# A change to a kernel

A Trainium2 kernel in raw Bass. Each change is traced through the code before it is run; then its result is given, and at the end why.

## The inputs

The reference program's inputs, by name, type and shape:

~~~text
L0_attn_a_hidden_states: float32 [8, 512, 128]
L0_attn_a_Wq: float32 [128, 128]
L0_attn_a_Wk: float32 [128, 128]
L0_attn_a_Wv: float32 [128, 128]
L0_attn_a_Wg: float32 [128, 128]
L0_attn_a_Wo: float32 [128, 128]
L0_attn_a_sk_w1: float32 [128, 16]
L0_attn_a_sk_w2: float32 [16, 256]
L0_attn_a_sk_b2: float32 [256]
L0_attn_a_sv_w1: float32 [128, 16]
L0_attn_a_sv_w2: float32 [16, 256]
L0_attn_a_sv_b2: float32 [256]
L0_attn_a_gnorm_w: float32 [32]
L0_attn_b_wq: float32 [128, 128]
L0_attn_b_wk: float32 [128, 128]
L0_attn_b_wv: float32 [128, 128]
L0_attn_b_wo: float32 [128, 128]
L0_attn_b_pope_bias: float32 [16, 8]
L0_ffn_base_w: float32 [128, 128]
L0_ffn_base_b: float32 [128]
L0_ffn_lora_A: float32 [8, 128, 16]
L0_ffn_lora_B: float32 [8, 16, 128]
L0_ffn_router_w: float32 [8, 128]
L0_ffn_router_b: float32 [8]
L1_attn_a_W_k: float32 [128, 128]
L1_attn_a_W_v: float32 [128, 128]
L1_attn_a_W_o: float32 [128, 128]
L1_attn_b_wq: float32 [128, 128]
L1_attn_b_bq: float32 [128]
L1_attn_b_wk: float32 [128, 128]
L1_attn_b_bk: float32 [128]
L1_attn_b_wv: float32 [128, 128]
L1_attn_b_bv: float32 [128]
L1_attn_b_wo: float32 [128, 128]
L1_attn_b_bo: float32 [128]
L1_attn_b_wfq: float32 [128, 128]
L1_attn_b_bfq: float32 [128]
L1_attn_b_wfg: float32 [128, 128]
L1_attn_b_bfg: float32 [128]
L1_attn_b_up: float32 [16, 1, 8]
L1_attn_b_uz: float32 [16, 1, 8]
L1_ffn_fast_b: float32 [16, 16]
L1_ffn_w_fc: float32 [512, 128]
L1_ffn_w_proj: float32 [128, 512]
L1_ffn_u: float32 [512, 16]
L1_ffn_v: float32 [16, 128]
L1_ffn_gate: float32 []
~~~

## The kernel

This version passes the check below. Parts that the changes do not touch are left out, as marked.

~~~python
import math
from collections import namedtuple
import numpy as np
import concourse.bass as bass
from concourse import mybir
F32 = mybir.dt.float32
BF16 = mybir.dt.bfloat16
ALU = mybir.AluOpType
ACT = mybir.ActivationFunctionType
AX = mybir.AxisListType
P = 128
NB = 8
T = 512
NT = T // P
# ... lines 15 to 17 left out
GH = 4
NG = H // GH
GW = GH * DH
SH = 4
SD = D // SH
SM = 64
LOW = 16
# ... lines 25 to 34 left out
def wait_ge(eng, sem, value):
    if isinstance(value, int) and value <= 0:
        return
    eng.wait_ge(sem, value)
# ... lines 39 to 41 left out
    for sem, value in waits:
# ... lines 43 to 62 left out
    def __init__(self, nc, tag, count, plan, tensors=None, prior=None):
        self.tensors = tensors if tensors is not None else [nc.alloc_psum_tensor(f"{tag}_bank{i}", [P, 512], F32) for i in range(count)]
        self.prior = prior
        self.where = {name: bank for name, bank, _, _ in plan}
        self.readers = {name: readers for name, _, _, readers in plan}
        self.before, last = {}, {}
        uses = sorted((b + lag, k, name, bank, b) for k, (name, bank, lag, _) in enumerate(plan) for b in range(NB))
        for _, _, name, bank, b in uses:
            self.before[name, b] = last.get(bank)
            last[bank] = (name, b)
        self.last = last
    def take(self, pe, name, b):
        if self.before[name, b] is not None:
            earlier, eb = self.before[name, b]
            for sem in self.readers[earlier]:
                pe.wait_ge(sem, eb + 1)
        elif self.prior is not None:
            self.prior(pe, self.where[name])
        return self.tensors[self.where[name]]
    def of(self, name):
        return self.tensors[self.where[name]]
    def after_last(self, pe, bank):
        name, b = self.last[bank]
        for sem in self.readers[name]:
# ... lines 87 to 92 left out
    def __init__(self, nc, regions):
        self.nc, self.regions, self.used = nc, regions, [0] * len(regions)
    def alloc_sbuf_tensor(self, name, shape, dtype):
        size = math.prod(shape[1:]) * (2 if dtype == BF16 else 4) // 4
        room = -(-size // 8) * 8
        i = next(i for i, region in enumerate(self.regions) if self.used[i] + room <= region.shape[1])
        piece = self.regions[i][0:shape[0], self.used[i]:self.used[i] + size]
        self.used[i] += room
        if dtype != F32:
            piece = piece.bitcast(dtype)
        names = "abcd"[:len(shape) - 1]
        return piece.rearrange(f"p ({' '.join(names)}) -> p {' '.join(names)}", **dict(zip(names, shape[1:])))
# ... lines 105 to 109 left out
    def __init__(self, nc, sv, tag, wo, context=None):
        self.sv, self.wo, self.context = sv, wo, context
        self.ctxT = [nc.alloc_sbuf_tensor(f"{tag}_ctxT{u}", [P, T], F32) for u in range(2)]
        self.turned, self.ctxT_ready, self.projected, self.added = [
            nc.alloc_semaphore(f"{tag}_{n}") for n in ("ctx_turned", "ctxT_ready", "ctx_projected", "ctx_added")]
# ... lines 115 to 117 left out
        to = self.banks.take(pe, "ctx", b)
# ... lines 119 to 127 left out
        to = self.banks.take(pe, "out", b)
# ... lines 129 to 135 left out
class Norm:
    KEEP = 3
    def __init__(self, nc, sv, tag, bank, x_ready=None, keep=KEEP, x_loaded=None):
        self.sv, self.bank, self.x_ready, self.KEEP, self.x_loaded = sv, bank, x_ready, keep, x_loaded
        self.xnT_used = None
        sb = nc.alloc_sbuf_tensor
# ... lines 142 to 152 left out
    def of(self, b):
        return self.xnT[b % self.KEEP]
# ... lines 155 to 187 left out
    def turn(self, pe, b):
        pe.wait_ge(self.xn_ready, b + 1)
        to = self.banks.take(pe, self.bank, b)
# ... lines 191 to 197 left out
class Experts:
    def __init__(self, nc, sv, tag, norm):
        self.sv, self.norm = sv, norm
        def sb(name, shape):
            return [nc.alloc_sbuf_tensor(f"{tag}_{name}{u}", shape, F32) for u in range(2)]
        self.logits, self.top, self.less, self.keep = sb("logits", [P, NT, E]), sb("top", [P, NT, 8]), sb("less", [P, NT, E]), sb("keep", [P, NT, E])
        self.expd, self.kept, self.total, self.inv = sb("expd", [P, NT, E]), sb("kept", [P, NT, E]), sb("total", [P, NT]), sb("inv", [P, NT])
        self.weight, self.axw, self.axwT = sb("weight", [P, NT * E]), sb("axw", [P, NT, E * R]), sb("axwT", [P, T])
        (self.routed, self.logits_ready, self.top_ready, self.less_ready, self.exp_ready, self.kept_ready, self.total_ready, self.inv_ready,
         self.weight_ready, self.ax_done, self.axw_ready, self.ax_turned, self.axT_ready, self.lora_done, self.bias_added, self.x_done) = [
            nc.alloc_semaphore(f"{tag}_{n}") for n in
            ("routed", "logits_ready", "top_ready", "less_ready", "exp_ready", "kept_ready", "total_ready", "inv_ready",
             "weight_ready", "ax_done", "axw_ready", "ax_turned", "axT_ready", "lora_done", "bias_added", "x_done")]
        norm.xnT_used = self.lora_done
    def route(self, pe, b):
        pe.wait_ge(self.norm.xnT_ready, b + 1)
        to = self.banks.take(pe, "route", b)
# ... lines 215 to 219 left out
        to = self.banks.take(pe, "ax", b)
# ... lines 221 to 263 left out
    def turn(self, pe, b):
        pe.wait_ge(self.axw_ready, b + 1)
        to = self.banks.take(pe, "axT", b)
# ... lines 267 to 275 left out
        to = self.banks.take(pe, "res", b)
# ... lines 277 to 281 left out
    def bias(self, pool, b):
# ... lines 283 to 285 left out
    def add(self, dve, b):
# ... lines 287 to 290 left out
class SquaredRelu:
    def __init__(self, nc, sv, tag, norm, last_hidden):
        self.sv, self.norm = sv, norm
        self.r = [nc.alloc_sbuf_tensor(f"{tag}_r{u}", [P, NK, T], F32) for u in range(2)]
        self.h_done = [nc.alloc_semaphore(f"{tag}_h_done{k}") for k in range(NK)]
        self.relu_done = [nc.alloc_semaphore(f"{tag}_relu_done{k}") for k in range(NK)]
        self.sq_done = [nc.alloc_semaphore(f"{tag}_sq_done{k}") for k in range(NK)]
        self.o_done, self.x_done = [nc.alloc_semaphore(f"{tag}_{n}") for n in ("o_done", "x_done")]
        norm.xnT_used = self.h_done[last_hidden]
    def hidden(self, pe, b, k):
        pe.wait_ge(self.norm.xnT_ready, b + 1)
        to = self.banks.take(pe, f"h{k}", b)
# ... lines 303 to 314 left out
        to = self.banks.take(pe, "o", b)
# ... lines 316 to 320 left out
    def add(self, dve, b):
# ... lines 322 to 324 left out
class Split:
    def __init__(self, nc, tag, shape, stores=1, copies=2):
        self.STORES, self.COPIES = 16 * stores, copies
        self.parts = [nc.alloc_sbuf_tensor(f"{tag}_parts{u}", [shape[0], 3] + shape[1:], BF16) for u in range(copies)]
        self.rest = [nc.alloc_sbuf_tensor(f"{tag}_rest{u}", shape, F32) for u in range(2)]
        self.hi_ready, self.rest_ready, self.mid_ready, self.lo_ready, self.stored = [
            nc.alloc_semaphore(f"{tag}_{n}") for n in ("hi_ready", "rest_ready", "mid_ready", "lo_ready", "stored")]
# ... lines 332 to 340 left out
    def low(self, dve, b):
        dve.wait_ge(self.mid_ready, b + 1)
        dve.tensor_tensor(self.part(b, 2), self.left(b), self.part(b, 1), ALU.subtract).then_inc(self.lo_ready, 1)
class PrepareDistance:
    ALPHA = float(np.sqrt(2.0 * DH ** -0.5))
    def __init__(self, nc, sv, tag, norm, ps_n, before):
        self.sv, self.norm, self.ps_n, self.before = sv, norm, ps_n, before
        self.split = Split(nc, f"{tag}_q", [P, T])
        self.square = [nc.alloc_sbuf_tensor(f"{tag}_square{u}", [P, T], F32) for u in range(2)]
        self.nsplit = Split(nc, f"{tag}_n", [P, T])
        (self.zeroed, self.q_done, self.v_done, self.square_ready, self.n_done, self.v_ready) = [
            nc.alloc_semaphore(f"{tag}_{n}") for n in ("zeroed", "q_done", "v_done", "square_ready", "n_done", "v_ready")]
        norm.xnT_used = self.v_done
# ... lines 354 to 357 left out
        to = self.banks.take(pe, "q", b)
        pe.matmul(to[:, :], self.sv.l1a_wk[:, :], self.norm.of(b)[:, :], start=True, stop=True).then_inc(self.q_done, 1)
    def value(self, pe, b):
        to = self.banks.take(pe, "v", b)
# ... lines 362 to 398 left out
class PreparePolar:
    def __init__(self, nc, sv, tag, norm, middle, context, ps_qk):
        self.sv, self.norm, self.ps_qk = sv, norm, ps_qk
        sb, sem = nc.alloc_sbuf_tensor, nc.alloc_semaphore
# ... lines 403 to 413 left out
        norm.xnT_used = self.v_done
# ... lines 415 to 419 left out
        pi, angle, sv = 3.1415925, self.angle, self.sv
# ... lines 421 to 445 left out
        to = self.banks.take(pe, "v", b)
# ... lines 447 to 491 left out
class PrepareGated:
    SHARP = float(np.sqrt(2.0) / T)
    def __init__(self, nc, sv, tag, norm, early):
        self.sv, self.norm = sv, norm
        def sb(memory, name, shape=(P, T)):
            return [memory.alloc_sbuf_tensor(f"{tag}_{name}{u}", list(shape), F32) for u in range(2)]
# ... lines 498 to 503 left out
        (self.consts_ready, self.q_done, self.k_done, self.v_done, self.q_ready, self.c_done, self.g_done, self.gb_ready, self.v_ready, self.cT_ready,
         self.z_done, self.p_done, self.ez_ready, self.steep_ready, self.th_ready, self.dist_ready, self.slope_ready, self.curve_ready) = [
            nc.alloc_semaphore(f"{tag}_{n}") for n in
            ("consts_ready", "q_done", "k_done", "v_done", "q_ready", "c_done", "g_done", "gb_ready", "v_ready", "cT_ready",
             "z_done", "p_done", "ez_ready", "steep_ready", "th_ready", "dist_ready", "slope_ready", "curve_ready")]
        norm.xnT_used = self.v_done
# ... lines 510 to 514 left out
        to = self.banks.take(pe, "q", b)
        pe.matmul(to[:, :], self.sv.l1b_w[:, 0, :], self.norm.of(b)[:, :], start=True, stop=True).then_inc(self.q_done, 1)
    def key(self, pe, b):
        to = self.banks.take(pe, "k", b)
        pe.matmul(to[:, :], self.sv.l1b_w[:, 1, :], self.norm.of(b)[:, :], start=True, stop=True).then_inc(self.k_done, 1)
    def value(self, pe, b):
        to = self.banks.take(pe, "v", b)
# ... lines 522 to 555 left out
        to = self.banks.take(pe, "c", b)
# ... lines 557 to 559 left out
        to = self.banks.take(pe, "g", b)
# ... lines 561 to 574 left out
        to = self.banks.take(pe, "z", b)
        pe.matmul(to[:, :], self.sv.l1b_up[:, 1, :], self.cT[b % 2][:, :], start=True, stop=True).then_inc(self.z_done, 1)
    def position(self, pe, b):
        to = self.banks.take(pe, "p", b)
# ... lines 579 to 587 left out
        act.activation(steep, steep, ACT.Square, bias=self.consts[:, 1:2], scale=self.SHARP).then_inc(self.steep_ready, 1)
# ... lines 589 to 595 left out
        act.activation(dist, dist, ACT.Identity, bias=self.sv.gate_center[:, :], scale=-T / 2.0).then_inc(self.dist_ready, 1)
# ... lines 597 to 612 left out
class PolarPhase:
    STEPS = NB + 11
    def __init__(self, nc, sv, tag, early, middle, context, late, psum):
        self.sv = sv
        norm, norm2 = self.norm, self.norm2 = Norm(early, sv, f"{tag}_n", "xnT"), Norm(early, sv, f"{tag}_m", "xnT2")
        ffn = self.ffn = Experts(early, sv, f"{tag}_f", norm)
        prep = self.prep = PreparePolar(late, sv, f"{tag}_p", norm2, middle, context, psum[:, 2:4, :])
        norm2.x_ready = ffn.x_done
        self.place = (4, 7, 5, 6, 0, 1)
        banks = self.banks = Banks(nc, tag, 6, (
            ("res", 4, 3, (ffn.x_done,)), ("xnT2", 1, 4, (norm2.xnT_ready,)), ("v", 5, 4, (prep.v_ready,)), ("route", 2, 1, (ffn.logits_ready,)),
            ("xnT", 0, 0, (norm.xnT_ready,)), ("axT", 1, 2, (ffn.axT_ready,)), ("ax", 3, 1, (ffn.axw_ready,))), tensors=[psum[:, i, :] for i in self.place])
        norm.banks = norm2.banks = ffn.banks = prep.banks = banks
# ... lines 626 to 648 left out
        norm, norm2, ffn, prep = self.norm, self.norm2, self.ffn, self.prep
# ... lines 650 to 664 left out
        norm, norm2, ffn, prep = self.norm, self.norm2, self.ffn, self.prep
# ... lines 666 to 668 left out
        norm, norm2, ffn, prep = self.norm, self.norm2, self.ffn, self.prep
# ... lines 670 to 697 left out
        norm, norm2, ffn, prep = self.norm, self.norm2, self.ffn, self.prep
# ... lines 699 to 702 left out
        norm, norm2, ffn, prep = self.norm, self.norm2, self.ffn, self.prep
# ... lines 704 to 736 left out
        norm, norm2, ffn, prep = self.norm, self.norm2, self.ffn, self.prep
# ... lines 738 to 744 left out
        sv, prep = self.sv, self.prep
        for split, to, places in zip(prep.split, (sv.polar_q, sv.polar_k), (Q_PLACE, K_PLACE)):
# ... lines 747 to 751 left out
class DistancePhase:
    STEPS = NB + 8
    def __init__(self, nc, sv, tag, wo, psum, before):
        self.sv, self.before = sv, before
        out = self.out = OutProjection(nc, sv, f"{tag}_o", wo, before)
        norm, norm2 = self.norm, self.norm2 = Norm(nc, sv, f"{tag}_n", "xnT", out.added), Norm(nc, sv, f"{tag}_m", "xnT2")
        ffn = self.ffn = Experts(nc, sv, f"{tag}_f", norm)
        free = [before.ring_place(use) for use in before.last_uses]
        self.place = (free[0], before.scores[0], free[1], free[2], free[3], before.scores[1], before.scores[2], before.pv_place)
        prep = self.prep = PrepareDistance(nc, sv, f"{tag}_p", norm2, psum[:, self.place[7], :], before)
        norm2.x_ready = ffn.x_done
        banks = self.banks = Banks(nc, tag, 7, (
            ("route", 3, 2, (ffn.logits_ready,)), ("ctx", 0, 0, (out.ctxT_ready,)), ("ax", 4, 2, (ffn.axw_ready,)), ("out", 2, 0, (out.added,)),
            ("v", 6, 5, (prep.v_ready,)), ("xnT", 0, 1, (norm.xnT_ready,)), ("axT", 1, 2, (ffn.axT_ready,)),
            ("q", 5, 4, (prep.square_ready, prep.split.rest_ready)), ("res", 2, 2, (ffn.x_done,)), ("xnT2", 1, 3, (norm2.xnT_ready,))), tensors=[psum[:, i, :] for i in self.place[0:7]], prior=lambda pe, i: before.bank_done(pe, self.place[i]))
        out.banks = norm.banks = norm2.banks = ffn.banks = prep.banks = banks
# ... lines 768 to 781 left out
        out, norm, norm2, ffn, prep = self.out, self.norm, self.norm2, self.ffn, self.prep
# ... lines 783 to 805 left out
        out, norm, norm2, ffn, prep = self.out, self.norm, self.norm2, self.ffn, self.prep
# ... lines 807 to 835 left out
        out, norm, norm2, ffn, prep = self.out, self.norm, self.norm2, self.ffn, self.prep
# ... lines 837 to 862 left out
        out, norm, norm2, ffn, prep = self.out, self.norm, self.norm2, self.ffn, self.prep
# ... lines 864 to 870 left out
        sv, prep = self.sv, self.prep
# ... lines 872 to 875 left out
        sv, prep = self.sv, self.prep
# ... lines 877 to 880 left out
class GatedPhase:
    STEPS = NB + 4
    def __init__(self, nc, sv, tag, wo, early, late, psum):
        self.sv = sv
# ... lines 885 to 887 left out
        norm, norm2 = self.norm, self.norm2 = ffn_norm, Norm(early, sv, f"{tag}_m", "xnT2")
# ... lines 889 to 891 left out
        banks = self.banks = Banks(nc, tag, 8, (
            ("h2", 4, 1, (ffn.relu_done[2],)), ("h0", 2, 1, (ffn.relu_done[0],)), ("h3", 5, 1, (ffn.relu_done[3],)), ("h1", 3, 1, (ffn.relu_done[1],)),
            ("c", 5, 2, (prep.cT_ready,)), ("o", 1, 1, (ffn.x_done,)), ("ctx", 0, 0, (out.ctxT_ready,)), ("out", 1, 0, (out.added,)),
            ("z", 6, 2, (prep.ez_ready,)), ("v", 4, 2, (prep.v_ready,)), ("p", 7, 2, (prep.th_ready,)), ("xnT2", 0, 1, (norm2.xnT_ready,)),
            ("q", 2, 1, (prep.q_ready,)), ("xnT", 0, 0, (norm.xnT_ready,)), ("k", 3, 1, (prep.k_split.rest_ready,)), ("g", 5, 1, (prep.gb_ready,))), tensors=[psum[:, i, :] for i in self.place])
# ... lines 897 to 1034 left out
class LastPhase:
    STEPS = NB + 6
    def __init__(self, nc, sv, tag, wo, bo, to_dram, psum, before):
        self.sv, self.bo, self.to_dram = sv, bo, to_dram
        out = self.out = OutProjection(nc, sv, f"{tag}_o", wo, before)
        norm = self.norm = Norm(nc, sv, f"{tag}_n", "xnT", out.added)
        ffn = self.ffn = SquaredRelu(nc, sv, f"{tag}_f", norm, last_hidden=0)
        self.bo_added, self.stored = nc.alloc_semaphore(f"{tag}_bo_added"), nc.alloc_semaphore(f"{tag}_stored")
        free = [before.ring_place(use) for use in before.last_uses]
        self.place = (free[0], free[2], free[1], before.scores[0], before.scores[1], before.scores[2], before.pv_place, free[3])
        banks = self.banks = Banks(nc, tag, 8, (
            ("h1", 5, 4, (ffn.relu_done[1],)), ("h2", 6, 4, (ffn.relu_done[2],)), ("ctx", 0, 0, (out.ctxT_ready,)), ("xnT", 1, 3, (norm.xnT_ready,)),
            ("h0", 4, 4, (ffn.relu_done[0],)), ("o", 3, 5, (ffn.x_done,)), ("out", 2, 0, (out.added,)), ("h3", 7, 3, (ffn.relu_done[3],))), tensors=[psum[:, i, :] for i in self.place], prior=lambda pe, i: before.bank_done(pe, self.place[i]))
        out.banks = norm.banks = ffn.banks = banks
# ... lines 1049 to 1110 left out
class AttentionBuffers:
    VW = 2 * 16
    SLOTS = NG
    PROBS = 3
    def __init__(self, nc, tag):
        def sb(name, shape, dtype=F32):
            return nc.alloc_sbuf_tensor(f"{tag}_{name}", shape, dtype)
        self.q_stack = [sb(f"q_stack{u}", [P, GH, T], BF16) for u in range(self.SLOTS)]
        self.k_stack = [sb(f"k_stack{u}", [P, GH, T], BF16) for u in range(self.SLOTS)]
        self.v_ones = [sb(f"v_ones{u}", [P, NT, GH, self.VW]) for u in range(2)]
        self.probs = [sb(f"probs{c}", [P, GH, T]) for c in range(self.PROBS)]
        self.ctxT = [sb(f"ctxT{u}", [P, T]) for u in range(2)]
        self.inv = [sb(f"inv{u}", [P, NT, GH, 2]) for u in range(2)]
        self.prepared = nc.alloc_semaphore(f"{tag}_prepared")
# ... lines 1125 to 1129 left out
    def set_up(self, pool):
# ... lines 1131 to 1138 left out
class Attention:
    N = NB * NG
    TILES = GH * NT
    ORDER = [(2 * pair + parity, t) for pair in range(GH // 2) for t in range(NT) for parity in range(2)]
    ONES = float(np.array([0x3F803F80], np.uint32).view(np.float32)[0])
    def __init__(self, nc, sv, tag, buf, psum, places, loads, rows=0, first=0, second=0, fixed=None, before=None):
# ... lines 1145 to 1158 left out
        if self.with_max:
# ... lines 1160 to 1166 stand in the diff
        self.bank_zeroed, self.filled, self.loaded = sem("bank_zeroed"), [sem(f"filled{u}") for u in range(buf.SLOTS)], [sem(f"loaded{u}") for u in range(buf.SLOTS)]
        self.scores_done, self.exp_done, self.pv_done = sem("scores_done"), sem("exp_done"), sem("pv_done")
# ... lines 1169 to 1175 stand in the diff
        for s in range(self.N + self.LAG):
# ... lines 1177 to 1183 stand in the diff
        uses.append(("ctx", self.N - 1))
# ... lines 1185 to 1200 left out
    def load(self, sp, n):
        b, g = divmod(n, NG)
        sp.wait_ge(self.filled[g], self.FILLS)
        wait_ge(sp, self.scores_done, self.UNITS * (n - self.buf.SLOTS + 1))
        for part in self.loads(b, g, self.buf.q_stack[g], self.buf.k_stack[g]):
            for src, dst in part:
# ... lines 1207 to 1217 stand in the diff
                self.max_to_stack(sp, n - 2)
        for n in range(skip, self.N):
# ... lines 1220 to 1222 left out
            if self.with_max:
                self.max_to_stack(sp, n - 2)
# ... lines 1225 to 1231 stand in the diff
        b, g = divmod(n, NG)
        wait_ge(pool, self.pv_done, NT * (n - 1))
        self.before.values_ready(pool, b)
        pool.tensor_copy(self.buf.v_ones[n % 2][:, :, :, 16 * (n % 2):16 * (n % 2) + DH],
                         self.sv.vtok[:, tiles_of(b), g * GW:(g + 1) * GW].rearrange("p t (h d) -> p t h d", h=GH)).then_inc(self.v_copied, 1)
    def split_max(self, pool, n):
        pool.wait_ge(self.bank_free, self.nth["tile", n, self.TILES - 1] + 1)
# ... lines 1239 to 1292 left out
    def turn_max(self, pe, n):
        pe.wait_ge(self.parts_ready, n + 1)
        to = self.bank(pe, ("max", n))[:, :].bitcast(BF16)
        for i in range(2):
            last = pe.transpose(to[0:self.TILES, i * P:(i + 1) * P], self.max_parts[:, i, :], self.sv.ident_bf[:, :])
        last.then_inc(self.bank_full, 1)
    def tensor(self, pe, s):
        n, m, PER = s, s - self.LAG, self.PER
        tiles = self.with_max and n < self.N
# ... lines 1302 to 1308 stand in the diff
                    self.unit(pe, m, PER * c + i)
                    self.unit(pe, m, PER * c + i + 1)
# ... lines 1311 to 1317 stand in the diff
            elif c == 0 and m >= 1:
# ... lines 1319 to 1364 left out
    def fill_odd_key(self, act, u):
        act.activation(self.buf.k_stack[u][0:self.rows, 1:GH:2, :],
                       self.fixed[0:self.rows, 1, :].unsqueeze(1).to_broadcast([self.rows, GH // 2, T]), ACT.Copy).then_inc(self.filled[u], 1)
# ... lines 1368 to 1374 left out
    def reduce_tile(self, dve, n, i):
# ... lines 1376 to 1378 left out
            wait_ge(dve, self.parts_ready, n - 1)
# ... lines 1380 to 1386 stand in the diff
        raw = self.full(dve, ("ctx", m))[:, :].rearrange("p (t h u c) -> p t h u c", t=NT, h=GH, u=2)
        inv = self.buf.inv[m // 2 % 2]
# ... lines 1389 to 1391 left out
        for u in range(2):
            first = (g - 1 + u) * GW
            last = dve.tensor_tensor(self.sv.ctx[:, tiles_of(b), first:first + GW].rearrange("p t (h d) -> p t h d", h=GH),
                                     raw[:, :, :, u, 0:DH], over(inv[:, :, :, u], P, NT, GH, DH), ALU.mult)
# ... lines 1396 to 1399 left out
    def vector_chunk(self, dve, s, c):
# ... lines 1401 to 1407 stand in the diff
        if c == 2 and s - self.LAG >= 1 and (s - self.LAG) % 2 == 0:
            self.normalise(dve, s - self.LAG - 1)
    def vector_end(self, dve):
        if not self.with_max:
# ... lines 1412 to 1425 left out
def split_loads(q, k, b, g, parity, q_stack, k_stack, first_at, second_at):
    rows = q.shape[3]
    own, heads = slice(parity, GH, 2), slice(g * GH + parity, (g + 1) * GH, 2)
    first, second = 64 * parity + first_at, 64 * (1 - parity) + second_at
    def of(parts, i, n):
        return parts[b, heads, i:i + n, :, :].rearrange("h i r t -> (i r) h t")
# ... lines 1432 to 1444 left out
def l1b_loads(sv):
    def loads(b, g, q_stack, k_stack):
        queries, keys = [], []
        for parity in range(2):
# ... lines 1449 to 1453 left out
            queries.append((gates[0:GATE_FIRST], q_stack[first:first + GATE_FIRST, own, :]))
            queries.append((gates[GATE_FIRST:], q_stack[second:second + GATE_SECOND, own, :]))
        return queries, keys
    return loads
# ... lines 1458 to 1464 stand in the diff
            return [nc.alloc_sbuf_tensor(f"{tag}_{name}{u}", shape, F32) for u in range(copies)]
        def sem(name, n=None):
# ... lines 1467 to 1474 stand in the diff
        self.w_sum = [sb("w_sum2_", [P, W2]), sb("w_sum3_", [P, W2])]
        self.products = sb("rope_product", [P, NT, 2 * SH, HALF], 4)
        self.qk = sb("qk", [P, NT, 2 * D])
        self.kT, self.qT = sb("kT", [P, T]), sb("qT", [P, T])
        self.state = [None] + [sb(f"state{t}_", [P, W2 + P]) for t in (1, 2, 3)]
# ... lines 1480 to 1482 left out
        self.top, self.total = sb("top", [P, NT * SH]), sb("total", [P, NT * SH])
        self.pzT = self.zvT
        self.a_masked = sb("a_masked", [P, SH, NT, P])
# ... lines 1486 to 1488 left out
# ... lines 1489 to 1497 stand in the diff
        self.zk_ready, self.rzk_begun, self.newton_half = sem("zk_ready", 2), sem("rzk_begun"), sem("newton_half")
        self.wvT_done, self.wvT_ready, self.scan_done, self.lzv_ready, self.rzv_ready = (
            sem("wvT_done", 2), sem("wvT_ready", 2), sem("scan_done", 2), sem("lzv_ready"), sem("rzv_ready"))
        self.rope_steps, self.rope_ready = sem("rope_steps"), sem("rope_ready")
        self.kT_done, self.qT_done, self.kT_ready, self.qT_ready = sem("kT_done"), sem("qT_done"), sem("kT_ready"), sem("qT_ready")
        self.state_done, self.state_ready = [None] + sem("state_done", 3), [None] + sem("state_ready", 3)
        self.S_done, self.m_ready, self.L_done, self.lg_ready = sem("S_done"), sem("m_ready", SH), sem("L_done", 2), sem("lg_ready", 2)
        self.top_ready, self.less_ready, self.exp_ready, self.total_ready, self.inv_ready, self.p_ready = (
            sem("top_ready"), sem("less_ready"), sem("exp_ready"), sem("total_ready"), sem("inv_ready"), sem("p_ready"))
        self.pT_done, self.pz_ready, self.A_done, self.a_ready = sem("pT_done", 2), sem("pz_ready", 2), sem("A_done"), sem("a_ready", SH)
        self.gT_done, self.g_steps, self.sig_ready, self.gated_ready = sem("gT_done"), sem("g_steps"), sem("sig_ready"), sem("gated_ready")
# ... lines 1509 to 1536 stand in the diff
        pe.matmul(to[:, 0:3 * D], self.norm.of(b)[:, t * P:(t + 1) * P], self.sv.slot_w[:, 0:3 * D], start=True, stop=True).then_inc(self.proj_done[t], 1)
    def qkv_copy(self, act, b, t):
        act.wait_ge(self.proj_done[t], b + 1)
        wait_ge(act, self.o_done, b - 2)
        act.activation(self.qkv[b % 3][:, t, :], self.banks.of(f"proj{t}")[:, 0:3 * D], ACT.Copy).then_inc(self.qkv_ready[t], 1)
# ... lines 1542 to 1562 left out
    def rope(self, pool, b):
# ... lines 1564 to 1573 left out
        wait_ge(pool, self.qT_done, b - 1)
# ... lines 1575 to 1584 stand in the diff
        wait_ge(dve, self.zk_done[t // 2], b - 1)
        wait_ge(dve, self.wvT_done[t // 2], b - 1)
        if t < NT - 1:
            wait_ge(dve, self.state_done[t + 1], b - 1)
            wait_ge(dve, self.sum_ready[1], b - 1)
        dve.tensor_scalar(self.w[b % 2][:, t, :], self.banks.of(f"slot{t}")[:, :], CLAMP, -CLAMP, ALU.min, ALU.max).then_inc(self.clip_done[t], 1)
    def weights(self, act, b, t):
        act.wait_ge(self.clip_done[t], b + 1)
        act.activation(self.w[b % 2][:, t, :], self.w[b % 2][:, t, :], ACT.Exp).then_inc(self.w_ready[t], 1)
    def sum_two(self, pool, b):
        W2, w = self.W2, self.w[b % 2]
# ... lines 1596 to 1599 left out
    def sum_three(self, pool, b):
        W2, w = self.W2, self.w[b % 2]
# ... lines 1602 to 1604 left out
    def key_sums(self, pe, b, i):
        W2, w, sv = self.W2, self.w[b % 2], self.sv
# ... lines 1607 to 1691 left out
    def states(self, pe, b, t):
        W2, w, s = self.W2, self.w[b % 2], t - 1
# ... lines 1694 to 1706 left out
    def scores(self, pe, b):
# ... lines 1708 to 1710 left out
        for t in range(NT):
            for h in range(SH):
                rows = slice(h * SD, (h + 1) * SD)
# ... lines 1714 to 1722 left out
    def slot_logits(self, pe, b, i):
        W2, u = self.W2, b % 2
# ... lines 1725 to 1742 left out
    def scale_logits(self, dve, b, i):
        W2 = self.W2
# ... lines 1745 to 1787 left out
    def attend(self, pe, b):
# ... lines 1789 to 1793 left out
        for t in range(NT):
            for h in range(SH):
                rows, pair = slice(h % 2 * SM, (h % 2 + 1) * SM), h // 2
# ... lines 1797 to 1804 left out
    def outputs(self, pe, b):
        W2, u = self.W2, b % 2
# ... lines 1807 to 1849 left out
    def add(self, dve, b):
# ... lines 1851 to 1853 left out
class FoldWeights:
    NAMES = (("L0_attn_b_wq", "L0_attn_b_wk", "L0_attn_b_wv", "L0_attn_b_wo"), ("L1_attn_a_W_k", "L1_attn_a_W_v", "L1_attn_a_W_o", "L0_ffn_base_w"))
    def __init__(self, nc, sv, tag, slot):
# ... lines 1857 to 1871 left out
        self.loaded, self.turned, self.copied, self.folded, self.kept, self.multiplied, self.low_ready, self.ternary_ready, self.ternary_turned, self.step = [
            nc.alloc_semaphore(f"{tag}_{n}") for n in
# ... lines 1874 to 1936 left out
    def turn(self, pe):
        sv, ident, bank = self.sv, self.sv.ident, self.banks.tensors
# ... lines 1939 to 1990 left out
    def finish(self, dve):
# ... lines 1992 to 1998 left out
        dve.tensor_tensor(sv.ffn1_fc[:, :], bank[0][:, :], self.lowrank, ALU.add)
def slot_phase(nc, sv, tag, a):
    sv.tag = tag
    with nc.cleanup_on_exit():
# ... lines 2003 to 2011 stand in the diff
            ("S0", 0, 1, (slot.m_ready[0],)), ("S1", 1, 1, (slot.m_ready[1],)), ("S2", 2, 1, (slot.m_ready[2],)), ("S3", 3, 1, (slot.m_ready[3],)),
# ... lines 2013 to 2015 left out
# ... lines 2016 to 2022 stand in the diff
        STEPS = range(NB + 3)
        LAST = NB + 1
        for_scalar = [(sv.slot_w[:, i * D:(i + 1) * D], a["L0_attn_a_" + n]) for i, n in enumerate(("Wq", "Wk", "Wv", "Wg"))]
# ... lines 2026 to 2035 stand in the diff
            def _(sp):
# ... lines 2037 to 2043 stand in the diff
                    load_x(b)
                for dst, src in later:
                    sp.dma_start(dst, src).then_inc(folding.loaded, 16)
                sp.wait_ge(folding.loaded, folding.all_loaded)
# ... lines 2048 to 2058 stand in the diff
                        slot.turn_q(pe, b)
# ... lines 2060 to 2085 left out
                    if s == LAST:
                        folding.turn(pe)
                    for b in batch(s, 3):
                        slot.project_out(pe, b)
                    for b in batch(s, 0):
                        slot.project(pe, b, 3)
# ... lines 2092 to 2099 stand in the diff
            def _(act):
# ... lines 2101 to 2107 stand in the diff
                        slot.low_copy(act, b)
# ... lines 2109 to 2142 left out
                    for b in batch(s, 0):
                        slot.qkv_copy(act, b, 3)
# ... lines 2145 to 2158 stand in the diff
                        slot.gate_product(dve, b)
# ... lines 2160 to 2207 left out
                folding.keep(dve)
# ... lines 2209 to 2218 stand in the diff
                slot.set_up_pool(pool)
# ... lines 2220 to 2230 left out
def middle_group(nc, sv):
    with nc.cleanup_on_exit():
        psum = nc.alloc_psum_tensor("m_psum", [P, 8, 512], F32)
        buf = AttentionBuffers(nc, "m")
        late = nc.alloc_sbuf_tensor("m_late", [P, 15744], F32)
# ... lines 2236 to 2351 left out
def last_group(nc, sv, out):
    with nc.cleanup_on_exit():
        psum = nc.alloc_psum_tensor("e_psum", [P, 8, 512], F32)
        buf = AttentionBuffers(nc, "e")
        late = nc.alloc_sbuf_tensor("e_late", [P, 16128], F32)
# ... lines 2357 to 2450 left out
def constants():
    f = np.float32
    rows = np.arange(P)
# ... lines 2454 to 2456 left out
    causal = (rows[:, None] <= rows[None, :]).astype(f)
    slot_mask = np.concatenate([rows[:, None] // SD == np.arange(SH)[None, :], rows[:, None] // SM == np.arange(2)[None, :]], 1).astype(f)
    half = SD // 2
# ... lines 2460 to 2470 left out
    low = off * off % 4
# ... lines 2472 to 2484 left out
def program(nc, a, out):
# ... lines 2486 to 2514 left out
    sv.ffn1_proj = sb("ffn1_proj", [P, NK, D], F32)
# ... lines 2516 to 2523 stand in the diff
    sv.l1b_up = sb("l1b_up", [P, 2, P], F32)
    sv.past = nc.alloc_semaphore("past")
    sv.polar_q = nc.dram_tensor("polar_q", (NB, H, 3, 2 * DH, T), BF16).ap()
    sv.polar_k = nc.dram_tensor("polar_k", (NB, H, 3, 2 * DH, T), BF16).ap()
    sv.dist_parts = nc.dram_tensor("dist_parts", (NB, 3, P, T), BF16).ap()
# ... lines 2529 to 2549 left out
~~~

## The check

Each version is built for the chip and then run in the instruction-level simulator with its race detector on. The run must end, and the outputs must be finite and agree with the reference within bounds. A version can fail by a data race, a semaphore race, a deadlock, NaN or inf, wrong values, a read of memory that it has not written, or a refusal by the build. The simulator fills memory that was never written with NaN and refuses most reads of bytes that still belong to an earlier tile.

## Change 1, to the kernel above

~~~diff
--- before.py
+++ after.py
@@ -1160,7 +1160,6 @@
             self.minus_max = [nc.alloc_sbuf_tensor(f"{tag}_minus_max{u}", [P, self.TILES], F32) for u in range(2)]
             self.max_parts = nc.alloc_sbuf_tensor(f"{tag}_max_parts", [P, 2, self.TILES], BF16)
             self.max_rows = nc.alloc_sbuf_tensor(f"{tag}_max_rows", [self.TILES, 2, P], BF16)
-            self.max_dram = nc.dram_tensor(f"{tag}_max_dram", (2, self.TILES, P), BF16).ap()
         def sem(name):
             return nc.alloc_semaphore(f"{tag}_{name}")
         self.zeroed = sem("zeroed")
@@ -1169,7 +1168,7 @@
         self.v_copied, self.ctxT_ready, self.inv_ready = sem("v_copied"), sem("ctxT_ready"), sem("inv_ready")
         self.bank_full, self.bank_free = sem("bank_full"), sem("bank_free")
         self.hi_ready, self.parts_ready = sem("hi_ready"), sem("parts_ready")
-        self.rows_stored, self.rows_loaded = sem("rows_stored"), sem("rows_loaded")
+        self.rows_loaded = sem("rows_loaded")
         self.LOADS = sum(len(part) for part in loads(0, 0, buf.q_stack[0], buf.k_stack[0]))
         self.FILLS = 3 if fixed is not None else 2
         uses = []
@@ -1177,7 +1176,7 @@
             for c in range(NT):
                 if self.with_max and s < self.N:
                     uses += [("tile", s, 4 * c + i) for i in range(4)]
-                if self.with_max and c == 0 and 1 <= s <= self.N:
+                if self.with_max and c == 1 and 1 <= s <= self.N:
                     uses.append(("max", s - 1))
                 if c == 2 and s - self.LAG >= 1 and (s - self.LAG) % 2 == 0:
                     uses.append(("ctx", s - self.LAG - 1))
@@ -1207,11 +1206,10 @@
                 sp.dma_start(dst, src).then_inc(self.loaded[g], 16)
     def max_to_stack(self, sp, n):
         sp.wait_ge(self.bank_free, self.nth["max", n] + 1)
-        wait_ge(sp, self.rows_loaded, 16 * n)
-        sp.dma_start(self.max_dram.rearrange("i r q -> r i q"), self.max_rows[:, :, :]).then_inc(self.rows_stored, 16)
-        sp.wait_ge(self.rows_stored, 16 * (n + 1))
-        sp.dma_start(self.buf.q_stack[n % self.buf.SLOTS][self.max_at:self.max_at + 2, :, :],
-                     self.max_dram.rearrange("i (h t) q -> i h (t q)", h=GH)).then_inc(self.rows_loaded, 16)
+        wait_ge(sp, self.rows_loaded, 32 * n)
+        for i in range(2):
+            sp.dma_start(self.buf.q_stack[n % self.buf.SLOTS][self.max_at + i:self.max_at + i + 1, :, :].rearrange("o h (t q) -> o (h t) q", q=P),
+                         self.max_rows[:, i, :]).then_inc(self.rows_loaded, 16)
     def sync(self, sp, skip):
         if self.with_max:
             for n in range(2, skip):
@@ -1225,7 +1223,7 @@
         if self.with_max:
             self.max_to_stack(sp, self.N - 2)
             self.max_to_stack(sp, self.N - 1)
-            sp.wait_ge(self.rows_loaded, 16 * self.N)
+            sp.wait_ge(self.rows_loaded, 32 * self.N)
     def fill_query(self, pool, u):
         pool.memset(self.buf.q_stack[u][0:self.rows, :, :].bitcast(F32), 0.0 if self.with_max else self.ONES).then_inc(self.filled[u], 1)
     def copy_v(self, pool, n):
@@ -1302,7 +1300,7 @@
         if n < self.N:
             pe.wait_ge(self.loaded[n % self.buf.SLOTS], 16 * self.LOADS * (n // self.buf.SLOTS + 1))
         if self.with_max and m >= 0:
-            pe.wait_ge(self.rows_loaded, 16 * (m + 1))
+            pe.wait_ge(self.rows_loaded, 32 * (m + 1))
         for c in range(NT):
             for i in range(0, PER, 2):
                 if m >= 0:
@@ -1311,7 +1309,7 @@
                 if tiles and i == 0:
                     for j in range(4):
                         self.tile(pe, n, 4 * c + j)
-            if self.with_max and c == 0 and 1 <= s <= self.N:
+            if self.with_max and c == 1 and 1 <= s <= self.N:
                 self.turn_max(pe, s - 1)
             if c > 0 and m >= 0:
                 self.pv(pe, m, c - 1)
@@ -1380,7 +1378,7 @@
         dve.tensor_reduce(self.minus_max[n % 2][:, k:k + 1], ps[:, :], AX.X, ALU.max, negate=True).then_inc(self.bank_free, 1)
     def evacuate_rows(self, dve, n):
         ps = self.full(dve, ("max", n))
-        wait_ge(dve, self.rows_stored, 16 * n)
+        wait_ge(dve, self.rows_loaded, 32 * n)
         dve.tensor_copy(self.max_rows[:, :, :], ps[:, :].bitcast(BF16)[0:self.TILES, 0:2 * P].rearrange("r (i q) -> r i q", i=2)).then_inc(self.bank_free, 1)
     def normalise(self, dve, m):
         b, g = divmod(m, NG)
@@ -1401,7 +1399,7 @@
         if self.with_max and s < self.N:
             for k in range(4 * c, 4 * c + 4):
                 self.reduce_tile(dve, s, k)
-        if self.with_max and c == 0 and 1 <= s <= self.N:
+        if self.with_max and c == 1 and 1 <= s <= self.N:
             self.evacuate_rows(dve, s - 1)
         if not self.with_max and c == 0 and s >= 1 and s % 2 == 0:
             self.evacuate(dve, s - 1)
@@ -1458,7 +1456,7 @@
 class SlotAttention:
     W2 = SH * SM
     GUARD = 40.0
-    def __init__(self, nc, sv, tag, norm, last_slot):
+    def __init__(self, nc, sv, tag, norm):
         self.sv, self.norm = sv, norm
         W2, HALF = self.W2, SD // 2
         def sb(name, shape, copies=2):
@@ -1467,8 +1465,7 @@
             if n is None:
                 return nc.alloc_semaphore(f"{tag}_{name}")
             return [nc.alloc_semaphore(f"{tag}_{name}{i}") for i in range(n)]
-        self.last_slot = last_slot
-        self.lowT = sb("lowT", [2 * LOW + 1, T])
+        self.lowT = sb("lowT", [P, T])
         self.qkv = sb("qkv", [P, NT, 3 * D], 3)
         self.w = [sv.vtok[:, u * 16:(u + 1) * 16, :].rearrange("p (t n) d -> p t (n d)", t=NT) for u in range(2)]
         self.masked = [sv.ctx[:, u * 16:(u + 1) * 16, :].rearrange("p (h t) q -> p h t q", h=SH) for u in range(2)]
@@ -1489,9 +1486,10 @@
         self.rms = self.o2
         self.state_mask = nc.alloc_sbuf_tensor(f"{tag}_state_mask", [P, W2 + P], F32)
         self.same_head = nc.alloc_sbuf_tensor(f"{tag}_same_head", [P, P], F32)
+        self.low_bias = nc.alloc_sbuf_tensor(f"{tag}_low_bias", [P, 2], F32)
         self.wo = sv.slot_wo
         self.consts = nc.alloc_sbuf_tensor(f"{tag}_consts", [P, 2], F32)
-        self.set_up, self.ones_row, self.low_done, self.lowT_ready = sem("set_up"), sem("ones_row"), sem("low_done"), sem("lowT_ready")
+        self.set_up, self.doubled, self.low_done, self.lowT_ready = sem("set_up"), sem("doubled"), sem("low_done"), sem("lowT_ready")
         self.proj_done, self.qkv_ready = sem("proj_done", NT), sem("qkv_ready", NT)
         self.slot_done, self.clip_done, self.w_ready = sem("slot_done", NT), sem("clip_done", NT), sem("w_ready", NT)
         self.sum_ready, self.zk_done, self.lz_ready, self.rzk_ready = sem("sum_ready", 2), sem("zk_done", 2), sem("lz_ready", 2), sem("rzk_ready")
@@ -1509,28 +1507,33 @@
         self.o_done, self.o2_ready, self.ms_done, self.ln_ready, self.rms_ready = (
             sem("o_done"), sem("o2_ready"), sem("ms_done"), sem("ln_ready"), sem("rms_ready"))
         self.on_ready, self.og_ready, self.out_done, self.x_done = sem("on_ready"), sem("og_ready"), sem("out_done"), sem("x_done")
-    def set_up_rows(self, dve):
-        for u in range(2):
-            last = dve.memset(self.lowT[u][2 * LOW:2 * LOW + 1, :], 1.0)
-        last.then_inc(self.ones_row, 1)
     def set_up_pool(self, pool):
         sv = self.sv
         pool.memset(self.consts[:, 0:1], EPS)
         pool.memset(self.consts[:, 1:2], self.GUARD)
+        pool.tensor_copy(sv.slot_w1[:, 64:128], sv.slot_w1[:, 0:64]).then_inc(self.doubled, 1)
+        pool.wait_ge(self.doubled, 1)
+        pool.tensor_copy(sv.slot_w2[64:128, :], sv.slot_w2[0:64, :]).then_inc(self.doubled, 1)
+        pool.wait_ge(self.doubled, 2)
         pool.tensor_copy(self.state_mask[:, 0:self.W2].rearrange("p (h m) -> p h m", h=SH), over(sv.slot_mask[:, 0:SH], P, SH, SM))
         pool.tensor_copy(self.state_mask[:, self.W2:].rearrange("p (i j d) -> p i j d", i=2, j=2),
                          sv.slot_mask[:, SH:SH + 2].unsqueeze(1).unsqueeze(3).to_broadcast([P, 2, 2, SD]))
         pool.tensor_copy(self.same_head[:, :].rearrange("p (h d) -> p h d", h=SH), over(sv.slot_mask[:, 0:SH], P, SH, SD))
+        pool.tensor_tensor(self.low_bias[:, :], sv.ident[:, LOW:64:32], sv.ident[:, 64 + LOW:128:32], ALU.add).then_inc(self.doubled, 1)
+        pool.wait_ge(self.doubled, 3)
+        pool.tensor_tensor(self.low_bias[:, 0:1], self.low_bias[:, 0:1], self.low_bias[:, 1:2], ALU.add)
         pool.tensor_scalar(self.wo[:, :], sv.slot_wo[:, :], sv.gnorm_col[:, 0:1], None, ALU.mult).then_inc(self.set_up, 1)
     def low(self, pe, b):
         pe.wait_ge(self.norm.xnT_ready, b + 1)
+        pe.wait_ge(self.set_up, 1)
         to = self.banks.take(pe, "low", b)
-        pe.matmul(to[0:2 * LOW, :], self.sv.slot_w1[:, :], self.norm.of(b)[:, :], start=True, stop=True).then_inc(self.low_done, 1)
+        pe.matmul(to[:, :], self.sv.slot_w1[:, :], self.norm.of(b)[:, :], start=True, stop=True).then_inc(self.low_done, 1)
     def low_copy(self, act, b):
         act.wait_ge(self.low_done, b + 1)
-        act.wait_ge(self.ones_row, 1)
-        wait_ge(act, self.slot_done[self.last_slot], b - 1)
-        act.activation(self.lowT[b % 2][0:2 * LOW, :], self.banks.of("low")[0:2 * LOW, :], ACT.Copy).then_inc(self.lowT_ready, 1)
+        act.wait_ge(self.set_up, 1)
+        for t in range(NT):
+            wait_ge(act, self.slot_done[t], b - 1)
+        act.activation(self.lowT[b % 2][:, :], self.banks.of("low")[:, :], ACT.Identity, bias=self.low_bias[:, 0:1]).then_inc(self.lowT_ready, 1)
     def project(self, pe, b, t):
         pe.wait_ge(self.norm.xnT_ready, b + 1)
         to = self.banks.take(pe, f"proj{t}", b)
@@ -1575,10 +1578,17 @@
         wait_ge(pool, self.state_done[3], b - 1)
         pool.tensor_tensor(turned[:, :, :, 0, :], self.products[0][:, :, :, :], self.products[1][:, :, :, :], ALU.subtract)
         pool.tensor_tensor(turned[:, :, :, 1, :], self.products[2][:, :, :, :], self.products[3][:, :, :, :], ALU.add).then_inc(self.rope_ready, 1)
-    def slot(self, pe, b, t):
+    def slots(self, pe, b):
+        W2, lowT, w2 = self.W2, self.lowT[b % 2], self.sv.slot_w2
         pe.wait_ge(self.lowT_ready, b + 1)
-        to = self.banks.take(pe, f"slot{t}", b)
-        pe.matmul(to[:, :], self.lowT[b % 2][:, t * P:(t + 1) * P], self.sv.slot_w2[:, :], start=True, stop=True).then_inc(self.slot_done[t], 1)
+        to = [self.banks.take(pe, f"slot{t}", b) for t in range(NT)]
+        for turn in range(2):
+            for t in range(NT):
+                r = (t + turn) % NT
+                half, rows = r % 2, slice(32 * r, 32 * r + LOW + 1)
+                done = pe.matmul(to[t][:, half * W2:(half + 1) * W2], lowT[rows, t * P:(t + 1) * P], w2[rows, :], start=True, stop=True)
+                if turn == 1:
+                    done.then_inc(self.slot_done[t], 1)
     def clip(self, dve, b, t):
         dve.wait_ge(self.slot_done[t], b + 1)
         wait_ge(dve, self.L_done[t // 2], b - 1)
@@ -2003,9 +2013,10 @@
         constants, memsets, x_loaded = nc.alloc_semaphore(f"{tag}_constants"), nc.alloc_semaphore(f"{tag}_memsets"), [
             nc.alloc_semaphore(f"{tag}_x_loaded{b}") for b in range(NB)]
         norm = Norm(nc, sv, f"{tag}_n", "xnT", keep=2, x_loaded=x_loaded)
-        slot = SlotAttention(nc, sv, tag, norm, last_slot=3)
+        slot = SlotAttention(nc, sv, tag, norm)
         norm.xnT_used = slot.gT_done
         banks = Banks(nc, tag, 8, (
+            ("slot0", 0, 1, (slot.clip_done[0],)), ("slot1", 1, 1, (slot.clip_done[1],)),
             ("slot2", 2, 1, (slot.clip_done[2],)), ("slot3", 3, 1, (slot.clip_done[3],)), ("zk0", 5, 1, (slot.zk_ready[0],)),
             ("state1", 7, 1, (slot.state_ready[1],)), ("kT", 5, 1, (slot.kT_ready,)), ("qT", 6, 1, (slot.qT_ready,)),
             ("state2", 7, 1, (slot.state_ready[2],)),
@@ -2016,7 +2027,7 @@
             ("L1", 6, 1, (slot.lg_ready[1],)), ("L0", 5, 1, (slot.lg_ready[0],)), ("proj1", 1, 0, (slot.qkv_ready[1],)),
             ("o", 4, 2, (slot.on_ready,)), ("proj0", 0, 0, (slot.qkv_ready[0],)), ("wvT1", 6, 1, (slot.wvT_ready[1],)),
             ("ms", 5, 2, (slot.ln_ready,)), ("out", 6, 3, (slot.x_done,)), ("proj3", 3, 0, (slot.qkv_ready[3],)), ("proj2", 2, 0, (slot.qkv_ready[2],)),
-            ("low", 4, 0, (slot.lowT_ready,)), ("gT", 5, 0, (slot.gated_ready,)), ("slot1", 1, 0, (slot.clip_done[1],)), ("slot0", 0, 0, (slot.clip_done[0],))))
+            ("low", 4, 0, (slot.lowT_ready,)), ("gT", 5, 0, (slot.gated_ready,))))
         norm.banks = slot.banks = banks
         folding = FoldWeights(nc, sv, f"{tag}_w", slot)
         later = folding.loads(a)
@@ -2026,10 +2037,10 @@
         for_scalar += [(sv.slot_mask[:, :], a["c_slot_mask"]), (sv.slot_wo[:, :], a["L0_attn_a_Wo"])]
         for_scalar += [(sv.gnorm_col[h * SD:(h + 1) * SD, 0:1], a["L0_attn_a_gnorm_w"].rearrange("(p o) -> p o", o=1)) for h in range(SH)]
         for_sync = [(sv.ident[:, :], a["c_ident"]), (sv.rope[:, :, :], a["c_rope"]),
-                    (sv.slot_w1[:, 0:LOW], a["L0_attn_a_sk_w1"]), (sv.slot_w1[:, LOW:2 * LOW], a["L0_attn_a_sv_w1"]), (sv.causal[:, :], a["c_causal"])]
-        for_sync += [(sv.slot_w2[0:LOW, 0:SH * SM], a["L0_attn_a_sk_w2"]), (sv.slot_w2[LOW:2 * LOW, SH * SM:], a["L0_attn_a_sv_w2"]),
-                     (sv.slot_w2[2 * LOW:2 * LOW + 1, 0:SH * SM], a["L0_attn_a_sk_b2"].rearrange("(o n) -> o n", o=1)),
-                     (sv.slot_w2[2 * LOW:2 * LOW + 1, SH * SM:], a["L0_attn_a_sv_b2"].rearrange("(o n) -> o n", o=1))]
+                    (sv.slot_w1[:, 0:LOW], a["L0_attn_a_sk_w1"]), (sv.slot_w1[:, 32:32 + LOW], a["L0_attn_a_sv_w1"]), (sv.causal[:, :], a["c_causal"])]
+        for_sync += [(sv.slot_w2[0:LOW, :], a["L0_attn_a_sk_w2"]), (sv.slot_w2[32:32 + LOW, :], a["L0_attn_a_sv_w2"]),
+                     (sv.slot_w2[LOW:LOW + 1, :], a["L0_attn_a_sk_b2"].rearrange("(o n) -> o n", o=1)),
+                     (sv.slot_w2[32 + LOW:32 + LOW + 1, :], a["L0_attn_a_sv_b2"].rearrange("(o n) -> o n", o=1))]
         ALL_CONSTANTS = 16 * (len(for_scalar) + len(for_sync))
         with nc.Block() as block:
             @block.sync
@@ -2037,7 +2048,7 @@
                 def load_x(b):
                     sp.dma_start(sv.x[:, b * NT:(b + 1) * NT, :], a["L0_attn_a_hidden_states"][b].rearrange("(t p) d -> p t d", p=P)).then_inc(x_loaded[b], 16)
                 load_x(0)
-                sp.wait_ge(memsets, 1)
+                sp.wait_ge(memsets, 2)
                 for dst, src in for_sync:
                     sp.dma_start(dst, src).then_inc(constants, 16)
                 for b in range(1, NB):
@@ -2048,11 +2059,10 @@
             @block.tensor
             def _(pe):
                 pe.wait_ge(constants, ALL_CONSTANTS)
-                pe.wait_ge(memsets, 3)
+                pe.wait_ge(memsets, 4)
                 for s in STEPS:
                     for b in batch(s, 1):
-                        slot.slot(pe, b, 2)
-                        slot.slot(pe, b, 3)
+                        slot.slots(pe, b)
                         slot.key_sums(pe, b, 0)
                         slot.states(pe, b, 1)
                         slot.turn_k(pe, b)
@@ -2092,8 +2102,6 @@
                         slot.project(pe, b, 2)
                         slot.low(pe, b)
                         slot.gate(pe, b)
-                        slot.slot(pe, b, 1)
-                        slot.slot(pe, b, 0)
                 folding.fold(pe)
                 folding.multiply(pe)
             @block.scalar
@@ -2101,7 +2109,7 @@
                 for dst, src in for_scalar:
                     act.dma_start(dst, src).then_inc(constants, 16)
                 act.preload_act_table_set("natural_log_exp_and_others")
-                act.wait_ge(memsets, 3)
+                act.wait_ge(memsets, 4)
                 for s in STEPS:
                     for b in batch(s, 1):
                         slot.qkv_copy(act, b, 2)
@@ -2145,14 +2153,13 @@
                         slot.qkv_copy(act, b, 0)
             @block.vector
             def _(dve):
-                slot.set_up_rows(dve)
                 for s in STEPS:
                     for b in batch(s, 0):
                         norm.statistics(dve, b)
                         norm.aggregate(dve, b)
                     if s == 0:
                         dve.wait_ge(constants, ALL_CONSTANTS)
-                        dve.wait_ge(memsets, 3)
+                        dve.wait_ge(memsets, 4)
                     for b in batch(s, 1):
                         slot.clip(dve, b, 1)
                         slot.clip(dve, b, 0)
@@ -2209,10 +2216,11 @@
                 folding.finish(dve)
             @block.gpsimd
             def _(pool):
+                pool.memset(sv.slot_w1[:, :], 0.0).then_inc(memsets, 1)
                 pool.memset(sv.slot_w2[:, :], 0.0).then_inc(memsets, 1)
                 pool.memset(sv.ones[:, :], 1.0).then_inc(memsets, 1)
                 pool.memset(sv.minus_half[:, :], -0.5).then_inc(memsets, 1)
-                pool.wait_ge(memsets, 3)
+                pool.wait_ge(memsets, 4)
                 norm.scale(pool, 0)
                 pool.wait_ge(constants, ALL_CONSTANTS)
                 pool.tensor_copy(sv.ident_bf[:, :], sv.ident[:, :])
@@ -2516,8 +2524,8 @@
     sv.slot_w = sb("slot_w", [P, 4 * D], F32)
     sv.slot_wo = sb("slot_wo", [P, D], F32)
     sv.slot_mask = sb("slot_mask", [P, SH + 2], F32)
-    sv.slot_w1 = sb("slot_w1", [P, 2 * LOW], F32)
-    sv.slot_w2 = sb("slot_w2", [2 * LOW + 1, 2 * SH * SM], F32)
+    sv.slot_w1 = sb("slot_w1", [P, P], F32)
+    sv.slot_w2 = sb("slot_w2", [P, SH * SM], F32)
     sv.l1b_w = sb("l1b_w", [P, 6, D], F32)
     sv.l1b_b = sb("l1b_b", [P, 4], F32)
     sv.l1b_u = sb("l1b_u", [P, 2], F32)
~~~

### Trace

1. Hunks in order.
- `max_dram` and `rows_stored` go.
- `("max", s-1)` moves from `c == 0` to `c == 1` in `uses`, in `tensor` and in `vector_chunk`.
- `max_to_stack` becomes two SBUF-to-SBUF DMAs, and `rows_loaded` counts 32 per group in `sync`, `tensor` and `evacuate_rows`.
- `lowT` grows to [128, T]. `low_bias` and `doubled` are new; `ones_row`, `set_up_rows` and `last_slot` go.
- `set_up_pool` copies halves of `slot_w1` and `slot_w2` and builds `low_bias`. `low` writes 128 rows, and `low_copy` becomes Identity with bias.
- `slot` becomes `slots`: eight matmuls over banks 0 to 3. The plan has slot0 and slot1 at lag 1, in front.
- Loads go to new rows, and the `memsets` totals become 4 and 2.
- `slot_w1` is [P, 128] and `slot_w2` is [P, 256].

2. Rotation of the max bank. At step s, chunk 1, `uses` holds tiles 4 to 7, then max s-1, and ctx only at chunk 2. The PE issues its tiles at `i == 0`, then `turn_max`, then `pv`. DVE does `reduce_tile` for k = 4..7, then `evacuate_rows`. All three lists moved by the same condition, so bank numbers agree for s = 1, a middle s and s = N. At s = N there are no tiles and max N-1 stands alone on each side.

3. Can the later turn starve the PE? Step s waits `rows_loaded >= 32*(m+1)` with m = s-LAG. Max s-1 was turned inside step s after that same wait before the change too, so a passing LAG must be at least 2. With LAG 2 the wait needs max s-2, turned in step s-1. The move by a chunk stays inside the step.

4. Semaphore `rows_loaded`. Group 0: no wait, two DMAs, total 32. Group 1 waits 32 before issuing, then reaches 64. Group N-1 ends at 32*N, which `sync` awaits. The Trainium skill on DMA warns that two DMAs in flight sharing a semaphore make intermediate values meaningless. Here every wait is at a multiple of 32 and no third DMA starts before the pair is complete, so only full totals are tested.

5. Reuse of `max_rows`. `evacuate_rows(n)` waits 32*n, so both DMAs of group n-1 have read it. The sync queue issues group n-1 after `load(n+1)`, which the PE itself needed for step n+1, and max n-1 was freed in step n. No cycle forms. The earlier wait on `rows_stored` had the same issue point.

6. Data path. Row r = h*NT+t of `max_rows[:, i, :]` is 128 values. The destination is one partition, `o h (t q) -> o (h t) q`, with h step 512 and t step 128, so it merges into 16 runs of 128. The old DRAM view used `(h t)` too, so the element order is unchanged. The destination keeps its partition in dim 0 with count 1, and later dims step inside the row, which is legal. One thing stands open: the shapes are [1, 16, 128] against [16, 128]. The element counts agree at 2048; whether the builder demands equal ranks is not shown by any line. The old occupants of the slot are finished because `load` waits on `scores_done` first.

7. Weights. `slot_w1` is zeroed (memsets 1), `slot_w2` is zeroed (2), and the sync queue waits 2 before its loads. Columns 0:16 and 32:48 are loaded and the rest are zero. `slot_w2` rows 0:17 hold key weights and bias, rows 32:49 value weights and bias, each 256 wide. The four other waits say 4, and the pool increments four times. Every byte of rows 0:64 is written before the pool, having waited for `ALL_CONSTANTS`, copies it.

8. The copies. `slot_w1[:, 64:128]` takes columns 0:64. `slot_w2[64:128]` takes rows 0:64, input starting at partition 0 and output at 64, both quadrant starts. For GpSimd across partitions the Trainium skill says a core serves its own sixteen in ordinary work, and does not say outright that a shifted output is refused. This stays a small risk.

9. `low_bias`. `ident[:, 16:64:32]` is columns 16 and 48; `ident[:, 80:128:32]` is 80 and 112. Their sum is [128, 2]. After `doubled >= 3`, column 0 += column 1 gives ones exactly at partitions 16, 48, 80, 112. The following pool operation increments `set_up`. Each Q7 core takes instructions in order and the increment needs all cores, so `set_up` covers the last addition.

10. `low` waits for `set_up`, then writes 128x512 fp32, one bank. Row 16 is x times a zero column, plus bias 1. Identity is in every table set by the Trainium skill's page on ScalarE, so no switch is needed. `low_copy` for b = 2 waits for all four `slot_done` at 1, so batch 0 has left `lowT[0]`; for b = 7 it waits 6, covering batch 5.

11. `slots` by hand. Turn 0: t=0,1,2,3 use r=0,1,2,3, halves 0,1,0,1. Turn 1: r=1,2,3,0, halves 1,0,1,0. Each bank gets both halves. r=2 reads rows 64:81, key weights again; r=3 reads 96:113, values. The operands are [17,128] and [17,256] starting in the same row group. The output is [128,256].

12. The second `start=True` clears the bits of the whole bank. The first half's data stays, and no later matmul accumulates there, so the values survive.

13. Different row tiles write one bank: bank 0 gets r=0, then r=1. Could they overlap? The Trainium skill on PSUM says such writes at once collide. Between them stand t=1, 2, 3 on row tiles 1, 2, 3. The second write of bank 0 needs row tile 1, which is still streaming t=1, started after t=0, and matmuls start and end in program order. With 256 columns each, tile 1 frees only after t=0 has streamed. Likewise bank 3: r=3, then r=0 behind the turn 1 use of r=3. The rotation keeps the pairs apart, and the halves are disjoint columns. A detector wanting a semaphore across row tiles would object; none is printed.

14. Bank plan. In step s the PE calls `slots(s-1)` first, and the plan lists slot0..slot3 first at lag 1. Bank 0 before slot0(b) is proj0(b), ready from ScalarE's `qkv_copy(b, 0)` at the end of step b. Bank 2 needs `qkv_copy(b, 2)`, ScalarE's first work of step b+1, and `low_copy` is the next printed line. ScalarE therefore does not wait for `slots` first. Vector's `clip` of t = 1, 0 follows in the same step, and S0 comes later than slot0 as before. At s = 8 the trip for b = 7 runs, before `folding.turn` at 9.

15. Removed waits. `ones_row` had a single reader, `low_copy`, now on `set_up`. The pool reaches `set_up_pool` after constants and `norm.scale(pool, 0)`, neither of which waits on `low`. Space: +384 and -1024 bytes, and a few for `low_bias`; `lowT` keeps its bytes per partition.

16. Weighing. No certain fault was found. The riskiest new access is two row tiles in one bank, closed by `r = (t + turn) % NT`; behind it stand the rank difference in the DMA and the shifted GpSimd copy. The forecast is that the version passes.

Verdict before the run: it passes the check (chance of passing: 70 in 100).

### Result

The version failed with a data race.

~~~text
PsumBankConflict: PSUM bank conflict (core 0): PE WRITE(s1_bank0) and the earlier PE WRITE(s1_bank0) both use PSUM bank 0, partitions 0-31, and nothing orders them: the earlier instruction is PE instruction #11 and engine PE is only synchronized with PE instructions through #9. PSUM collision: two Tensor Engine matmuls from different row tiles (stationary operands at SBUF partitions 0 and 32, tiling mode 32x128) write the same PSUM bank quadrant (partitions 0-127 and 0-127) without ordering. The PE array runs different row tiles of one tiling mode concurrently; on trn2 this is NRT error 1004 (PSUM_COLLISION) at 4 or more fp32 columns per matmul and silently wrong sums at 1-2 columns.
Prior Instruction I-138 :  PE Matmult wait:S[s1_qkv_ready3]>=1 out=[dt.float32@s1_bank0_set:[[512, 128], [1, 256]]] in=[dt.float32@slot_w2_set:[[256, 17], [1, 256]], dt.float32@s1_lowT0_set:[[512, 17], [1, 128]]] start_tensor_calc=True stop_tensor_calc=True tile_size=(32, 128) tile_position=(0, 0) 
Current Instruction I-142 :  PE Matmult out=[dt.float32@s1_bank0_set+256:[[512, 128], [1, 256]]] in=[dt.float32@slot_w2_set+8192:[[256, 17], [1, 256]], dt.float32@s1_lowT0_set+16384:[[512, 17], [1, 128]]] start_tensor_calc=True stop_tensor_calc=True tile_size=(32, 128) tile_position=(32, 0)  update:S[s1_slot_done0]++1
~~~

## Trying a fix

The message pairs I-138 with I-142, both writing s1_bank0. By its addresses I-138 is turn 0, t=0: r=0, `slot_w2` rows 0:17, columns 0:256, tile position (0, 0). I-142 is turn 1, t=0: r=1, rows 32:49, columns 256:512, tile position (32, 0). I-138 is PE instruction #11, while PE is synchronized only through #9. Three matmuls stand between the two, but spacing in the queue is no order between row tiles. The new loop in `slots` set this off, and banks 1 to 3 repeat it. One repair is to make PE wait for turn 0's completion before turn 1. One semaphore on turn 0's last matmul covers all four banks, because matmuls complete in program order, and each turn still uses four row tiles.

~~~diff
--- before.py
+++ after.py
@@ -1491,4 +1491,5 @@
         self.consts = nc.alloc_sbuf_tensor(f"{tag}_consts", [P, 2], F32)
         self.set_up, self.doubled, self.low_done, self.lowT_ready = sem("set_up"), sem("doubled"), sem("low_done"), sem("lowT_ready")
+        self.half_done = sem("half_done")
         self.proj_done, self.qkv_ready = sem("proj_done", NT), sem("qkv_ready", NT)
         self.slot_done, self.clip_done, self.w_ready = sem("slot_done", NT), sem("clip_done", NT), sem("w_ready", NT)
@@ -1584,4 +1585,6 @@
         to = [self.banks.take(pe, f"slot{t}", b) for t in range(NT)]
         for turn in range(2):
+            if turn == 1:
+                pe.wait_ge(self.half_done, b + 1)
             for t in range(NT):
                 r = (t + turn) % NT
@@ -1590,4 +1593,6 @@
                 if turn == 1:
                     done.then_inc(self.slot_done[t], 1)
+                elif t == NT - 1:
+                    done.then_inc(self.half_done, 1)
     def clip(self, dve, b, t):
         dve.wait_ge(self.slot_done[t], b + 1)
~~~

Batch b raises `half_done` to b+1 before turn 1 waits for b+1, so the wait always ends and orders all four pairs. The counts of `slot_done` stay one per batch, so `clip` and `low_copy` need no change. The patch adds one semaphore, which likely fits, and no memory. The remaining risk is a second fault hidden behind this early stop, in the new bank plan or the max rows' two DMAs. Chance of passing: 77 in 100.

The patched version passed the check.

The run confirms that a completed turn 0 before turn 1 satisfies the race detector, and that no second fault shows in the simulator; the patched version was not run on a chip. The wait cures the fault but adds more order than needed: bank 0's second matmul waits for all four of turn 0, not only for the one that writes bank 0. That the new semaphore "likely fits" was a guess at left-out lines.

## Why change 1 failed

The deciding rule is on the Trainium skill's PSUM page: different row tiles must not access one bank at the same time, and software must synchronize them. Disjoint columns do not help. Before the change, `slot` wrote each bank with one matmul, and `take` waited for the readers of the bank's earlier use, so no such pair existed.

The skill measures such writes as error 1004 when they overlap. Whether this rotated order overlaps on a chip is not run: the tensor engine page has matmuls complete in program order, and each row tile is reused only in rotation, so harm is unclear.

The trace in hindsight. Step 13 went wrong. It found the exact pair, "bank 0 gets r=0, then r=1", then closed it with timing: "tile 1 frees only after t=0 has streamed" and "The rotation keeps the pairs apart". It took an inferred separation for an order between row tiles. It even wrote that a detector wanting a semaphore would object and that "none is printed", yet the check names a race detector.

The printed `slots` shows the gap: `then_inc` runs only for turn 1, and nothing waits between the turns.

Step 16 repeated the error by saying that the formula for r closes the risk; that formula gives each bank its two row tiles. Step 12 holds about the written-bits but settles only the data of disjoint columns, not simultaneous access. Step 11 assigns rows and halves correctly, and the patched version keeps that assignment.

To carry over. When a change packs small-K matmuls from different row tiles of one tiling mode into one PSUM bank, and their outputs share a 32-partition quadrant, look for a completion wait or an explicit drain between each such pair; one may cover several pairs. Neither disjoint columns nor an estimated gap between issues replaces it.
